# A change to a kernel

A Trainium2 kernel in raw Bass. Each change is traced through the code before it is run; then its result is given, and at the end why.

## The inputs

From the reference program:

~~~python
kernel_name = 'mk_recurrent_d2_jaxref_r8_56ee85'
~~~

The reference program's inputs, by name, type and shape:

~~~text
L0_attn_x: float32 [4, 1024, 128]
L0_attn_Wq: float32 [128, 128]
L0_attn_Wk: float32 [128, 128]
L0_attn_Wv: float32 [128, 128]
L0_attn_Wproj: float32 [128, 128]
L0_attn_lq1: float32 [8]
L0_attn_lk1: float32 [8]
L0_attn_lq2: float32 [8]
L0_attn_lk2: float32 [8]
L0_ffn_w_gate: float32 [352, 128]
L0_ffn_w_up: float32 [352, 128]
L0_ffn_w_down: float32 [128, 352]
L1_attn_Wq: float32 [128, 128]
L1_attn_Wk: float32 [128, 128]
L1_attn_Wv: float32 [128, 128]
L1_attn_Wo: float32 [128, 128]
L1_attn_norm_const: float32 [1, 16, 1, 1]
L1_ffn_wg: float32 [8, 128]
L1_ffn_w1: float32 [8, 256, 128]
L1_ffn_w3: float32 [8, 256, 128]
L1_ffn_w2: float32 [8, 128, 256]
~~~

## The kernel

This version passes the check below. Parts that the changes do not touch are left out, as marked.

~~~python
import math
from contextlib import ExitStack, contextmanager
import numpy as np
import concourse.bass as bass
from concourse import mybir
F32 = mybir.dt.float32
F16 = mybir.dt.float16
U32 = mybir.dt.uint32
ALU = mybir.AluOpType
ACT = mybir.ActivationFunctionType
AX = mybir.AxisListType
ds = bass.ds
P = 128
BATCH, T, C = 4, 1024, 128
TILES = BATCH * T // P
# ... lines 16 to 39 left out
ROW = C + 1
# ... lines 41 to 55 left out
def bcast(ap, axis, n):
    wide = ap.unsqueeze(axis)
    shape = list(wide.shape)
    shape[axis] = n
    return wide.broadcast_to(shape)
def once(eng, sem, count):
    if not (isinstance(count, int) and count <= 0):
        eng.wait_ge(sem, count)
# ... lines 64 to 67 left out
        def sb(name, cols, dt=F32):
            return ctx.enter_context(nc.sbuf_tensor(f"{label}_{name}", [P, cols], dt))[:, :]
        def bank(name, banks=1, dt=F32):
            return ctx.enter_context(nc.psum_tensor(f"{label}_{name}", [P, banks * (512 if dt == F32 else 1024)], dt))[:, :]
        def sem(name):
            sems.append(nc.alloc_semaphore(name=f"{label}_{name}"))
            return sems[-1]
# ... lines 75 to 77 left out
def load_x(eng, io, m, b, start=0, end=KB):
    src = io["L0_attn_x"].rearrange("b (t p) c -> b p t c", p=P)[b]
    dst = m.x[:, b * T:(b + 1) * T].rearrange("p (t c) -> p t c", c=C)
    return eng.dma_start(dst[:, start:end], src[:, start:end])
def project_phase(nc, io, m):
    with phase(nc, "project") as (sb, bank, sem), ExitStack() as ctx:
# ... lines 84 to 119 left out
        summed, rooted, rrms_made = (sem(n) for n in ("summed", "rooted", "rrms_made"))
# ... lines 121 to 125 left out
        qk_psum = qkv4[:, :, 0:2 * C].rearrange("p t (h d) -> p t h d", d=HD)
        part = [[x.rearrange("p (h s d) -> p h s d", s=4, d=HD) for x in pair] for pair in parts]
        rot_h = [x.rearrange("p (h d) -> p h d", d=HD) for x in rot]
        def rope(half, at):
            r = m.rope[:, half * GT * HD:(half + 1) * GT * HD].rearrange("p (t k) -> p t k", k=HD)
            return bcast(r[:, :, at:at + HD // 2], 2, 2 * HQK)
        def halves(x):
            return x.rearrange("p (t n d) -> p t n d", t=GT, d=HD // 2)
        def run(eng, body, after=lambda u: None):
# ... lines 135 to 147 left out
        def _(dve):
            def body(a, b, c, d):
# ... lines 150 to 156 left out
                if a:
                    g, odd = a
                    once(dve, normed, g)
# ... lines 160 to 172 left out
                if c:
                    g, odd = c
                    dve.wait_ge(turned, g + 1)
                    once(dve, k_low, g)
                    cs = qcos.rearrange("p (t w h s d) -> p t w h s d", t=GT, w=2, s=2, d=HD // 2)
                    sn = qsin.rearrange("p (t w h s d) -> p t w h s d", t=GT, w=2, s=2, d=HD // 2)
                    for w in range(2):
                        r = rot[w].rearrange("p (t h s d) -> p t h s d", t=GT, s=2, d=HD // 2)
                        nc.vector.tensor_tensor(r[:, :, :, 0], cs[:, :, w, :, 0], sn[:, :, w, :, 1], ALU.add)
                        ins = nc.vector.tensor_tensor(r[:, :, :, 1], cs[:, :, w, :, 1], sn[:, :, w, :, 0], ALU.subtract)
                    ins.then_inc(rotated, 1)
                if a:
# ... lines 185 to 188 left out
                    once(dve, xn_saved[odd], (g - odd) * 8)
                    once(dve, x_turned, g - 1)
# ... lines 191 to 194 left out
                if b:
                    g, odd = b
                    dve.wait_ge(squared, 2 * g + 2)
                    nc.vector.tensor_reduce(ssum, sq.rearrange("p (n d) -> p n d", d=HD), AX.X, ALU.add).then_inc(summed, 1)
                if b:
# ... lines 200 to 203 left out
                    for h in range(2):
                        dve.wait_ge(v_kept[h], g + 1)
                        tiles = slice(h * GT // 2, (h + 1) * GT // 2)
                        ins = nc.vector.tensor_tensor(qkn.rearrange("p (t h d) -> p t h d", t=GT, d=HD)[:, tiles], qk_psum[:, tiles],
                                                      bcast(rrms.rearrange("p (t h) -> p t h", t=GT)[:, tiles], 3, HD), ALU.mult)
                        ins.then_inc(half_normed[h], 1)
            def centre_values():
                value_w = m.att_w[:, 2 * P:3 * P].rearrange("p (h d) -> p h d", d=2 * HD)
                dve.wait_ge(att_in, 16)
                nc.vector.tensor_reduce(v_sum, value_w, AX.X, ALU.add).then_inc(v_summed, 1)
                dve.wait_ge(v_summed, 1)
                nc.vector.scalar_tensor_tensor(out=value_w, in0=bcast(v_sum, 2, 2 * HD), scalar=-1.0 / (2 * HD), in1=value_w,
                                               op0=ALU.mult, op1=ALU.add).then_inc(v_centred, 1)
# ... lines 217 to 270 left out
        def _(pool):
            def body(a, b, c, d):
                if c:
                    g, odd = c
                    pool.wait_ge(q_high, g + 1)
                    nc.gpsimd.tensor_tensor(part[odd][0][:, :, 2:4], bcast(rot_h[0], 2, 2), part[odd][0][:, :, 0:2],
                                            ALU.subtract).then_inc(q_low, 1)
                    pool.wait_ge(k_high, g + 1)
                    nc.gpsimd.tensor_tensor(part[odd][1][:, :, 1::2], bcast(rot_h[1], 2, 2), part[odd][1][:, :, 0::2],
# ... lines 280 to 293 left out
        def _(act):
# ... lines 295 to 300 left out
            def body(a, b, c, d):
# ... lines 302 to 306 left out
                if b:
                    g, odd = b
                    for h in range(2):
                        act.wait_ge(qkv_made[h], g + 1)
                        tiles = slice(h * GT // 2, (h + 1) * GT // 2)
                        nc.scalar.activation(sq.rearrange("p (t c) -> p t c", t=GT)[:, tiles], qkv4[:, tiles, 0:2 * C],
                                             ACT.Square).then_inc(squared, 1)
                        dst = m.v[:, ds((g - odd) * (T // 2), T)].rearrange("p (w t d) -> p t w d", w=PAIRS, d=C // PAIRS)
                        nc.scalar.activation(dst[:, odd * GT + h * GT // 2:odd * GT + (h + 1) * GT // 2],
                                             qkv4[:, tiles, 2 * C:3 * C].rearrange("p t (w d) -> p t w d", d=C // PAIRS),
                                             ACT.Copy).then_inc(v_kept[h], 1)
                if c:
                    g, odd = c
                    act.wait_ge(rotated, g + 1)
                    nc.scalar.activation(part[odd][0][:, :, 0:2], bcast(rot_h[0], 2, 2), ACT.Copy).then_inc(q_high, 1)
                if b:
                    g, odd = b
                    act.wait_ge(summed, g + 1)
                    nc.scalar.activation(sroot, ssum, ACT.Sqrt, bias=m.eps_rms[:, 0:1], scale=1.0 / HD).then_inc(rooted, 1)
                if c:
                    g, odd = c
                    nc.scalar.activation(part[odd][1][:, :, 0::2], bcast(rot_h[1], 2, 2), ACT.Copy).then_inc(k_high, 1)
# ... lines 329 to 344 left out
        def _(pe):
# ... lines 346 to 348 left out
            def turn_quads(group, quads):
                g, odd = group
                for q in quads:
                    if q >= 2:
                        pe.wait_ge(qk_kept[q - 2], g + 1)
                    else:
                        once(pe, qk_kept[q + 2], g)
# ... lines 356 to 360 left out
            def body(a, b, c, d):
                if b:
# ... lines 363 to 366 left out
                    for h in range(2):
                        once(pe, half_normed[h], g)
                        once(pe, v_kept[h], g)
                        for j in range(h * GT // 2, (h + 1) * GT // 2):
                            ins = nc.tensor.matmul(qkv4[:, j, 0:3 * C], xn_t[odd][:, j * P:(j + 1) * P],
                                                   m.att_w[:, 0:3 * C], start=True, stop=True)
# ... lines 373 to 380 left out
                if a:
# ... lines 382 to 385 left out
                    once(pe, xt_kept, g)
# ... lines 387 to 395 left out
            def after(u):
# ... lines 397 to 400 left out
                once(pe, w_kept, j)
# ... lines 402 to 422 left out
def fp4_part(nc, dve, part, src, buf, out, floor, steps, count):
# ... lines 424 to 433 left out
    if part == 2:
        return nc.vector.scalar_tensor_tensor(out=outb, in0=blocks, scalar=-FP4_SHRINK, in1=bcast(inverse, 2, BLK),
# ... lines 436 to 439 left out
    if part == 4:
        return nc.vector.scalar_tensor_tensor(out=out, in0=power, scalar=FP4_BASE, in1=out, op0=ALU.add,
                                              op1=ALU.add).then_inc(steps[4], 1)
    if part == 5:
        return nc.vector.scalar_tensor_tensor(out=out, in0=power, scalar=FP4_BASE, in1=out, op0=ALU.add,
                                              op1=ALU.subtract).then_inc(steps[5], 1)
    return nc.vector.tensor_tensor(outb, outb, bcast(scale, 2, BLK), ALU.mult)
def attention_phase(nc, io, m):
    with phase(nc, "attend") as (sb, bank, sem), ExitStack() as ctx:
# ... lines 449 to 465 left out
        ty = sb("down_tanh", P)
# ... lines 467 to 488 left out
        hq_made, h_turned, h_kept, down_made, ty_made, g_made = (
            sem(n) for n in ("hq_made", "h_turned", "h_kept", "down_made", "ty_made", "g_made"))
# ... lines 491 to 494 left out
        for k in range(STEPS):
            if k % PERIOD == GATE:
                ORDER.append(("gate", k // PERIOD))
# ... lines 498 to 520 left out
        def _(sp):
# ... lines 522 to 525 left out
            def clear(a):
                sp.dma_start(blank[ds(a, 1)].rearrange("a p r c -> (a p) r c"), bcast(zeros, 1, BLANK)).then_inc(slots_blank, 16)
# ... lines 528 to 539 left out
        def _(pool):
            def stage_v(it, slot):
# ... lines 542 to 545 left out
                else:
                    by = bcast(bcast(m.lam, 1, QUADS), 1, KB).broadcast_to([P, KB, QUADS, 2 * HD])
# ... lines 548 to 558 left out
            def square_heads(it):
                once(pool, head_var_made, it)
# ... lines 561 to 563 left out
            def quad(it, slot, last=False, heads_of=None):
                for u, (qc, segs) in enumerate(UNITS):
                    k = slot * NU + u
                    if u == 3 and not last:
                        once(pool, pv_made[NU - 1], 2 * it + slot)
# ... lines 569 to 592 left out
        def _(act):
            def exp(it, k, pair):
# ... lines 595 to 598 left out
                else:
                    once(act, pv_made[NU + u - PROBS // 2], 2 * it + slot)
# ... lines 601 to 604 left out
            def place(it, n):
                k, tick = divmod(n, 4)
                if (i := at_tile(n, GATE, 0)) is not None:
                    act.wait_ge(gate_made, 4 * it + i + 1)
                    nc.scalar.activation(th, buffer("gate", i)[:, 0:INNER], ACT.Tanh, scale=0.5).then_inc(th_made, 1)
                if k < STEPS and tick in (1, 3):
                    exp(it, k, tick // 2)
                if (i := at_tile(n, DOWN + 1, 0)) is not None:
                    act.wait_ge(down_made, 4 * it + i + 1)
                    nc.scalar.activation(ty, ps_f[:, 0:P], ACT.Tanh, scale=0.25).then_inc(ty_made, 1)
# ... lines 615 to 621 left out
        def _(dve):
            def divide_o(it, slot, qc):
# ... lines 624 to 628 left out
                nc.vector.tensor_tensor(dst, maps[:, :, 0:2 * HD], bcast(rden, 2, 2 * HD), ALU.mult).then_inc(o_divided[qc], 1)
                if slot == 1:
                    dve.wait_ge(o_divided[qc], 2 * it + 2)
                    both = m.ao[:, ds(it * AO + qc * NOB * 2 * HD, NOB * 2 * HD)].rearrange("p (c d) -> p c d", d=2 * HD)
                    nc.vector.tensor_tensor(both, dst, o_scaled[qc].rearrange("p (c d) -> p c d", d=2 * HD),
                                            ALU.add).then_inc(o_joined[qc], 1)
# ... lines 635 to 638 left out
            def place(it, n):
# ... lines 640 to 645 left out
                if n == 1:
                    dve.wait_ge(x_turned, it + 1)
                    once(dve, up_made, 4 * it)
                    nc.vector.tensor_copy(xq_t, (ps_f if isinstance(it, int) and it == 0 else buffer("x", 0))[:, 0:GN]).then_inc(xt_kept, 1)
                if (i := at_tile(n, GATE, 2)) is not None:
                    dve.wait_ge(th_made, 4 * it + i + 1)
                    nc.vector.scalar_tensor_tensor(out=h, in0=th, scalar=1.0, in1=buffer("gate", i)[:, 0:INNER], op0=ALU.add,
                                                   op1=ALU.mult).then_inc(u_made, 1)
                if (i := at_tile(n, GATE, 3)) is not None:
                    dve.wait_ge(u_made, 4 * it + i + 1)
                    dve.wait_ge(up_made, 4 * it + i + 1)
                    nc.vector.tensor_tensor(h, h, buffer("gate", i)[:, QC:QC + INNER], ALU.mult).then_inc(h_made, 1)
# ... lines 658 to 668 left out
                if (i := at_tile(n, DOWN + 1, 2)) is not None:
                    dve.wait_ge(ty_made, 4 * it + i + 1)
                    nc.vector.scalar_tensor_tensor(out=m.g0[:, ds(it * GN + i * P, P)], in0=ty, scalar=1.0, in1=ps_f[:, 0:P],
                                                   op0=ALU.add, op1=ALU.mult).then_inc(g_made, 1)
# ... lines 673 to 679 left out
                if n == LATE:
                    dve.wait_ge(head_squared, it + 1)
                    nc.vector.tensor_reduce(m.head_var[:, ds(it * NH, NH)], head_sq.rearrange("p (n d) -> p n d", d=2 * HD),
                                            AX.X, ALU.add).then_inc(head_var_made, 1)
            nc.vector.tensor_tensor(lam_prod, m.lam_in[:, 0:2 * HD], m.lam_in[:, 2 * HD:4 * HD], ALU.mult).then_inc(lam_step, 1)
            dve.wait_ge(lam_step, 1)
            nc.vector.tensor_reduce(lam_sum, lam_prod.rearrange("p (a d) -> p a d", d=HD), AX.X, ALU.add).then_inc(lam_step, 1)
            dve.wait_ge(act_small, 1)
            nc.vector.tensor_scalar(norm_exp, norm_exp, 1.0, None, ALU.add).then_inc(norm_step, 1)
# ... lines 689 to 693 left out
            nc.vector.tensor_scalar(m.lam, lam_exp[:, 1:2], lam_exp[:, 0:1], -LAMBDA_INIT, ALU.subtract, ALU.add).then_inc(lam_step, 1)
            mask = m.block_mask.rearrange("p (h d) -> p h d", d=HD)
            nc.vector.tensor_tensor(mask, mask, bcast(norm_div, 2, HD), ALU.mult)
            run(dve, place)
        @block.tensor
        def _(pe):
            def wait_free(it, *use):
# ... lines 701 to 707 left out
                elif user[0] == "gate":
                    once(pe, h_made, 4 * it + user[1] + 1)
                else:
                    once(pe, exp_made[user[1] % NU][user[2]], 2 * it + user[1] // NU + 1)
# ... lines 712 to 734 left out
            def values(it, k):
# ... lines 736 to 739 left out
                if segs[0][0] == 0:
                    if qc >= 1:
                        pe.wait_ge(o_kept[qc - 1], 2 * it + slot + 1)
                    else:
                        once(pe, o_kept[NQC - 1], 2 * it + slot)
# ... lines 745 to 754 left out
            def gate(it, i):
                pe.wait_ge(xt_kept, it + 1)
                wait_free(it, "gate", i)
                nc.tensor.matmul(buffer("gate", i)[:, 0:INNER], xq_t[:, i * P:(i + 1) * P], m.gu_w[:, 0:INNER], start=True,
                                 stop=True).then_inc(gate_made, 1)
            def up(it, i):
                nc.tensor.matmul(buffer("gate", i)[:, QC:QC + INNER], xq_t[:, i * P:(i + 1) * P], m.gu_w[:, INNER:2 * INNER],
                                 start=True, stop=True).then_inc(up_made, 1)
            def turn_hidden(it, i):
                pe.wait_ge(hq_made, 4 * it + i + 1)
                once(pe, g_made, 4 * it + i)
# ... lines 766 to 774 left out
            def place(it, n):
                k, tick = divmod(n, 4)
                first = isinstance(it, int) and it == 0
                if k < STEPS:
# ... lines 779 to 783 left out
                    if tick == 0:
                        if alone:
                            gate(it, k // PERIOD)
# ... lines 787 to 808 left out
def linear_phase(nc, io, m):
    with phase(nc, "linear") as (sb, bank, sem), ExitStack() as ctx:
# ... lines 811 to 816 left out
        prod = sb("gated", T)
# ... lines 818 to 820 left out
        qk_sq = sb("qk_square", HT * 2 * C)
        qk = sb("qk1", TB * 2 * C)
# ... lines 823 to 830 left out
        before, earlier = sb("tokens_before", P), sb("experts_before", EXPERTS * EXPERTS)
# ... lines 832 to 841 left out
        after = sb("next_expert", BODIES, U32)
# ... lines 843 to 846 left out
        y_turned, proj_made, gated, x1_made = (sem(n) for n in ("y_turned", "proj_made", "gated", "x1_made"))
# ... lines 848 to 869 left out
        qk_tile = qk.rearrange("p (t c) -> p t c", c=2 * C)
        batch = lambda x, u: x[:, u * T:(u + 1) * T]
        row = lambda c, t: m.rows[c][:, t * ROW:(t + 1) * ROW]
        token = lambda t: m.rows[0][:, t * ROW:t * ROW + C]
        def run(eng, turn):
            for u in range(BATCH):
                turn(u, heads=u + 2 < BATCH, tokens=u + 1 < BATCH, result=u >= 1)
        def bank_pair(part):
            return c4[:, (part % 2) * HT:(part % 2 + 1) * HT]
        def head_norm(eng, u):
            for w in range(PAIRS):
                src = batch(m.ao, u)[:, w * NOB * 2 * HD:(w + 1) * NOB * 2 * HD].rearrange("p (c d) -> p c d", d=2 * HD)
                rec = hrstd[:, u * NH + w * NOB:u * NH + (w + 1) * NOB]
                ins = eng.tensor_tensor(by_pair[:, :, w], src, bcast(rec, 2, 2 * HD), ALU.mult)
# ... lines 884 to 886 left out
        def _(sp):
# ... lines 888 to 891 left out
            for u in range(BATCH):
                for h in range(2):
                    sp.wait_ge(normed[h], u + 1)
                once(sp, row_copied, 16 * u)
                sp.dma_start(rows[1][:, u * TB:(u + 1) * TB, 0:C],
                             rows[0][:, u * TB:(u + 1) * TB, 0:C]).then_inc(row_copied, 16)
# ... lines 898 to 905 left out
        def _(dve):
# ... lines 907 to 910 left out
            def turn_heads(u):
                dve.wait_ge(head_normed, u + 1)
                once(dve, proj_made, u)
                nc.vector.transpose(y_t, y).then_inc(y_turned, 1)
            def gate(u):
                dve.wait_ge(proj_made, u + 1)
                nc.vector.scalar_tensor_tensor(out=prod, in0=ps_f, scalar=0.25, in1=batch(m.g0, u), op0=ALU.mult,
                                               op1=ALU.mult).then_inc(gated, 1)
                dve.wait_ge(gated, u + 1)
                nc.vector.tensor_tensor(batch(m.x, u), batch(m.x, u), prod, ALU.add).then_inc(x1_made, 1)
# ... lines 921 to 930 left out
            def norm_terms(u):
                dve.wait_ge(sdev_made, u + 1)
                once(dve, normed[1], u)
# ... lines 934 to 940 left out
            def first_choice(u):
# ... lines 942 to 944 left out
                then(nc.vector.tensor_tensor(grid(hot1), grid(logit), bcast(top1, 2, EXPERTS), ALU.is_equal), u, 2)
                then(nc.vector.tensor_tensor(hot1, hot1, order, ALU.mult), u, 3)
                then(nc.vector.tensor_reduce(code, grid(hot1), AX.X, ALU.max), u, 4)
                then(nc.vector.tensor_tensor(grid(hot1), grid(order), bcast(code, 2, EXPERTS), ALU.is_equal), u, 5)
            def second_logits(u):
                then(nc.vector.scalar_tensor_tensor(out=rest, in0=hot1, scalar=-3.0e38, in1=logit, op0=ALU.mult, op1=ALU.add), u, 6)
                then(nc.vector.tensor_reduce(top2, grid(rest), AX.X, ALU.max), u, 7)
                nc.vector.tensor_tensor(m.gap[:, u * TB:(u + 1) * TB], top2, top1, ALU.subtract)
                then(nc.vector.tensor_tensor(grid(hot2), grid(rest), bcast(top2, 2, EXPERTS), ALU.is_equal), u, 8)
            def second_choice(u):
                then(nc.vector.tensor_tensor(hot2, hot2, order, ALU.mult), u, 9)
                then(nc.vector.tensor_reduce(code, grid(hot2), AX.X, ALU.max), u, 10)
                then(nc.vector.tensor_tensor(grid(hot2), grid(order), bcast(code, 2, EXPERTS), ALU.is_equal), u, 11)
                once(dve, rank_made, u)
                nc.vector.tensor_tensor(hot[:, 0:LG], hot1, hot2, ALU.add).then_inc(hot_made, 1)
            def norm_sums(u, part):
                dve.wait_ge(qk_squared[part], u + 1)
                nc.vector.tensor_reduce(nsum, qk_sq.rearrange("p (n d) -> p n d", d=HD), AX.X, ALU.add).then_inc(nsum_made[part], 1)
            def norm_qk(u, part):
# ... lines 964 to 966 left out
                if part == 0:
                    once(dve, q_turned, u)
                dve.wait_ge(v_kept[part], u + 1)
                dst = qk_tile[:, part * HT:(part + 1) * HT].rearrange("p t (h d) -> p t h d", d=HD)
                nc.vector.scalar_tensor_tensor(out=dst, in0=bcast(nrec.rearrange("p (t h) -> p t h", t=HT), 3, HD), scalar=1e12,
                                               in1=bank_pair(part)[:, :, 0:2 * C].rearrange("p t (h d) -> p t h d", d=HD),
# ... lines 973 to 976 left out
            def place_pairs(u):
                dve.wait_ge(rank_made, u + 1)
                then(nc.vector.tensor_tensor(grid(place), grid(ps_b[:, 512:512 + LG]), bcast(reached, 1, TB), ALU.add), u, 12)
                nc.vector.tensor_tensor(reached, reached, ps_b[:, 512 + LG:512 + LG + EXPERTS], ALU.add)
                nc.vector.tensor_tensor(hot1, hot1, place, ALU.mult)
                then(nc.vector.tensor_tensor(hot2, hot2, place, ALU.mult), u, 13)
                nc.vector.tensor_reduce(slot1, grid(hot1), AX.X, ALU.add)
                then(nc.vector.tensor_reduce(slot2, grid(hot2), AX.X, ALU.add), u, 14)
                for c, slot in enumerate((slot1, slot2)):
                    ins = nc.vector.tensor_scalar(m.slot_index[u][c], slot, 0.0, None, ALU.add)
                ins.then_inc(index_made, 1)
            def list_tiles(g):
# ... lines 989 to 997 left out
                next(nc.vector.tensor_scalar(n_tiles, n_tiles, P / 2 - 0.5, 1.0 / P, ALU.add, ALU.mult), 6)
                next(nc.vector.tensor_scalar(n_tiles, n_tiles, ROUND_MAGIC, ROUND_MAGIC, ALU.add, ALU.subtract), 1)
                nc.vector.tensor_scalar(unused, n_tiles, -1.0, float(ROOM[g]), ALU.mult, ALU.add)
                next(nc.vector.tensor_tensor(by8(lead), by8(earlier), bcast(n_tiles, 1, EXPERTS), ALU.mult), 2)
                next(nc.vector.tensor_reduce(first, by8(lead), AX.X, ALU.add), 3)
                next(nc.vector.tensor_tensor(end, first, n_tiles, ALU.add), 4)
                next(nc.vector.tensor_tensor(sel, by8(tile_nof[:, 0:n * EXPERTS]), bcast(end, 1, n), ALU.is_ge), 5)
                next(nc.vector.tensor_reduce(tile_exp[:, at:at + n], sel, AX.X, ALU.add), 7)
                nc.vector.tensor_tensor(sel, sel, bcast(unused, 1, n), ALU.mult).then_inc(lists_made, 1)
                dve.wait_ge(lists_made, 4 * g + 1)
                nc.vector.tensor_reduce(shift_sum[:, 0:n], sel, AX.X, ALU.add).then_inc(lists_made, 1)
                dve.wait_ge(lists_made, 4 * g + 2)
                nc.vector.scalar_tensor_tensor(out=m.tile_place[:, at:at + n], in0=shift_sum[:, 0:n], scalar=float(START[g]),
                                               in1=by8(tile_nof[:, 0:n * EXPERTS])[:, :, 0], op0=ALU.add,
                                               op1=ALU.add).then_inc(lists_made, 2)
            def spell_bodies():
# ... lines 1014 to 1017 left out
                nc.vector.tensor_reduce(word, by_body, AX.X, ALU.add)
                nc.vector.tensor_tensor(carry, by_body[:, :, BODY - 2], by_body[:, :, BODY - 1], ALU.add).then_inc(words_made, 1)
# ... lines 1020 to 1022 left out
                nc.vector.scalar_tensor_tensor(out=word[:, 1:BODIES], in0=carry[:, 0:BODIES - 1], scalar=float(EXPERTS) ** (2 - BODY),
                                               in1=word[:, 1:BODIES], op0=ALU.mult, op1=ALU.add).then_inc(words_made, 1)
# ... lines 1025 to 1052 left out
            gate(0), turn_heads(1), stat(0), norm_terms(0)
            def turn(u, heads=True, tokens=True, result=True):
                first_choice(u)
                if result:
# ... lines 1057 to 1061 left out
                if tokens:
                    gate(u + 1)
# ... lines 1064 to 1066 left out
                if tokens:
                    stat(u + 1)
                norm_qk(u, 2)
                if tokens:
# ... lines 1071 to 1078 left out
                if not tokens:
# ... lines 1080 to 1084 left out
        def _(pool):
# ... lines 1086 to 1092 left out
            for c in range(2):
                nc.gpsimd.iota(m.rows[c].bitcast(U32).rearrange("p (t c) -> p t c", c=ROW)[:, :, C], pattern=[[2 * P, TILES]],
# ... lines 1095 to 1109 left out
            def turn(u, heads=True, tokens=True, result=True):
# ... lines 1111 to 1125 left out
        def _(act):
# ... lines 1127 to 1141 left out
            def square_qk(u, part):
# ... lines 1143 to 1145 left out
                else:
                    once(act, nsum_made[PARTS - 1], u)
                nc.scalar.activation(qk_sq.rearrange("p (t c) -> p t c", t=HT), bank_pair(part)[:, :, 0:2 * C],
                                     ACT.Square).then_inc(qk_squared[part], 1)
                nc.scalar.activation(v[:, part * HT * P:(part + 1) * HT * P].rearrange("p (t c) -> p t c", t=HT),
                                     bank_pair(part)[:, :, 2 * C:3 * C], ACT.Copy).then_inc(v_kept[part], 1)
# ... lines 1152 to 1160 left out
            def keep_s(u):
                act.wait_ge(s_made, u + 1)
                nc.scalar.activation(batch(m.s1, u), ps_b, ACT.Copy).then_inc(s_kept, 1)
# ... lines 1164 to 1166 left out
            def turn(u, heads=True, tokens=True, result=True):
                square_qk(u, 1)
                root_qk(u, 1)
                if result:
# ... lines 1171 to 1173 left out
                if tokens:
                    dev(u + 1)
                square_qk(u, 3)
                if tokens:
# ... lines 1178 to 1180 left out
                if tokens:
# ... lines 1182 to 1184 left out
                if tokens:
# ... lines 1186 to 1190 left out
        def _(pe):
            def project(u):
                pe.wait_ge(y_turned, u + 1)
                once(pe, route[0], u)
# ... lines 1195 to 1213 left out
            def project_qkv(u, part):
                if part >= 2:
                    pe.wait_ge(qk_normed[part - 2], u + 1)
                else:
                    once(pe, qk_normed[PARTS + part - 2], u)
                for j in range(HT):
                    tile = part * HT + j
                    ins = nc.tensor.matmul(bank_pair(part)[:, j, 0:3 * C], xt[:, tile * P:(tile + 1) * P], m.att_w[:, 4 * P:7 * P],
                                           start=True, stop=True)
                ins.then_inc(qkv_made[part], 1)
            def count_ranks(u):
                pe.wait_ge(hot_made, u + 1)
                once(pe, s_kept, u)
                rank = ps_b[:, 512:512 + LG + EXPERTS]
                nc.tensor.matmul(rank, before16, hot, start=True, stop=False)
                for j in range(1, TB + 1):
                    ins = nc.tensor.matmul(rank[:, j * EXPERTS:LG + EXPERTS], ones16, hot[:, 0:LG + EXPERTS - j * EXPERTS],
                                           start=False, stop=j == TB)
                ins.then_inc(rank_made, 1)
            def multiply_kv(u, part):
                pe.wait_ge(qk_normed[part], u + 1)
                pe.wait_ge(v_kept[part], u + 1)
                if part == 0:
                    once(pe, s_kept, u)
                for j in range(part * HT, (part + 1) * HT):
                    ins = nc.tensor.matmul(ps_b[:, 0:P], v[:, j * P:(j + 1) * P], qk_tile[:, j, C:2 * C],
                                           start=j == 0, stop=j == TB - 1)
                if part == PARTS - 1:
                    ins.then_inc(kv_made, 1)
            def turn_q(u):
                pe.wait_ge(kvo_kept, u + 1)
                pe.wait_ge(route[13], u + 1)
                for j in range(TB):
                    ins = nc.tensor.transpose(ps_b[:, j * P:(j + 1) * P], qk_tile[:, j, 0:C], m.ident)
                ins.then_inc(q_turned, 1)
            def multiply_kvo(u):
                pe.wait_ge(kv_masked, u + 1)
                nc.tensor.matmul(ps_b[:, P:2 * P], kv, m.att_w[:, 7 * P:8 * P], start=True, stop=True).then_inc(kvo_made, 1)
            def attend(u):
                pe.wait_ge(qt_kept, u + 1)
                for j in range(TB):
                    ins = nc.tensor.matmul(ps_b[:, j * P:(j + 1) * P], q_t[:, j * P:(j + 1) * P], kvo, start=True, stop=True)
                ins.then_inc(s_made, 1)
            pe.wait_ge(const_made, 6)
            project(0)
            turn_x(0)
            route_logits(0), project_qkv(0, 0)
            def turn(u, heads=True, tokens=True, result=True):
                if tokens:
                    project(u + 1)
                project_qkv(u, 1)
                if result:
                    attend(u - 1)
                project_qkv(u, 2)
                count_ranks(u)
                project_qkv(u, 3)
                for part in range(PARTS - 1):
                    multiply_kv(u, part)
                if tokens:
                    turn_x(u + 1)
                    route_logits(u + 1)
                multiply_kv(u, PARTS - 1)
                if tokens:
                    project_qkv(u + 1, 0)
                multiply_kvo(u)
                turn_q(u)
            run(pe, turn)
            attend(BATCH - 1)
def expert_phase(nc, io, out, m):
    with phase(nc, "expert") as (sb, bank, sem), ExitStack() as ctx:
        SB = BODY
        TT = 4
        HANDS, LINE = TILES // TT, 4
        AMID = 2
        EARLY = 7
        gap_exp, w_1, w_2 = sb("gap_exp", TILES), sb("weight1", TILES), sb("weight2", TILES)
        x_in = m.x_pairs
        x_t = [sb(f"x_t{i}", P) for i in range(3)]
        th, silu = [sb(f"tanh{i}", EI) for i in range(3)], [sb(f"silu{i}", EI) for i in range(3)]
        act_e, act_t = [sb(f"hidden{i}", EI) for i in range(3)], [sb(f"hidden_t{i}", EI) for i in range(2)]
        y_out = [sb(f"y_out{i}", TRIO * P) for i in range(2)]
# ... lines 1295 to 1301 stand in the diff
        weigh_go, rows_scattered, spare_made = sem("weigh_go"), sem("rows_scattered"), sem("spare_made")
        x_loaded = [sem(f"x_loaded{i}") for i in range(2)]
        x_turned, xt_kept, h_made, th_made, silu_made, a_made, a_turned, at_kept, y_made, y_kept = (
            [sem(f"{n}{i}") for i in range(SB)] for n in (
                "x_turned", "xt_kept", "h_made", "th_made", "silu_made", "a_made", "a_turned", "at_kept", "y_made", "y_kept"))
        goal_kept, goal_set, y_sent = ([sem(f"{n}{i}") for i in range(2)] for n in ("goal_kept", "goal_set", "y_sent"))
        y_loaded, weighed, summed, ty_made, gated, scaled, res_made, stored = (
            [sem(f"{n}{k}") for k in range(LINE)] for n in (
                "y_loaded", "weighed", "summed", "ty_made", "gated", "scaled", "res_made", "stored"))
        send_go = sem("send_go")
        y_v = m.outputs[SPARE:SPARE + 2 * BATCH * T].rearrange("(n p) c -> p n c", p=P)
        out_v = out.rearrange("b (t p) c -> p (b t) c", p=P)
        by_tile = lambda x: x.rearrange("p (t c) -> p t c", c=C)
        x_tile = lambda s: x_in[s // TRIO][:, s % TRIO * ROW:s % TRIO * ROW + C]
        choice = lambda k, w: y_in[k % LINE].rearrange("p (t w c) -> p t w c", w=2, c=C)[:, :, w]
        tile = lambda x, k, j: x[k % LINE][:, j * P:(j + 1) * P]
        tokens = lambda x, k: x[:, k * TT * P:(k + 1) * TT * P]
        def run(eng, pairs, rest):
            pairs(0, first=True)
            with eng.Fori(1, BODIES - AMID) as b:
                pairs(b)
            for n in range(AMID):
                b = BODIES - AMID + n
                pairs(b, last=b == BODIES - 1, hands=(2 * n, 2 * n + 1))
            rest(BODIES - 1)
        ends = range(2 * AMID, HANDS)
        block = ctx.enter_context(nc.Block())
        @block.sync
        def _(sp):
            def load_next(b, wait_rows=False):
                for i in range(2):
                    sp.wait_ge(x_turned[TRIO * i + TRIO - 1], b + 1)
                    sp.wait_ge(goal_kept[i], b + 1)
                    if wait_rows and i == 0:
                        sp.wait_ge(rows_scattered, 16 * 2 * (TB - SOON))
                    for s in range(TRIO * i, TRIO * i + TRIO):
                        load_tile(sp, m, s, BODY * (b + 1) + s).then_inc(x_loaded[i], 16)
            def load_y(k):
                once(sp, summed[k % LINE], k // LINE)
# ... lines 1341 to 1347 stand in the diff
                load_next(b)
            load_next(CROSS - 1, wait_rows=True)
            load_next(CROSS)
            for i in range(2):
                sp.wait_ge(y_sent[i], 16 * TRIO * ((-(-SLOTS[0] // TRIO) + 1 - i) // 2))
            load_y(0), load_y(1)
            load_next(CROSS + 1)
            load_y(2), load_y(3)
# ... lines 1356 to 1366 stand in the diff
            for k in range(LINE):
                sp.wait_ge(y_loaded[k], 16 * HANDS // LINE)
                sp.wait_ge(stored[k], 16 * HANDS // LINE)
        @block.gpsimd
        def _(pool):
            def send(b, i):
                pool.wait_ge(goal_kept[i], b + 1)
                once(pool, y_sent[i], 16 * TRIO * b)
                pool.sem_inc(send_go, 1)
                nc.gpsimd.tensor_copy(goal_now[i], goal[:, ds(BODY * b + TRIO * i, TRIO)]).then_inc(goal_set[i], 1)
                pool.wait_ge(goal_set[i], b + 1)
                for j in range(TRIO):
                    pool.wait_ge(y_kept[TRIO * i + j], b + 1)
# ... lines 1380 to 1393 stand in the diff
                for i in range(2):
                    n = 2 * b + i
                    scatter_rows(pool, m, later[n * len(later) // (2 * EARLY):(n + 1) * len(later) // (2 * EARLY)], rows_scattered)
                    send(b, i)
            with pool.Fori(EARLY, BODIES - 1) as b:
# ... lines 1399 to 1411 stand in the diff
                c = s % 3
                dve.wait_ge(th_made[s], b + 1)
                nc.vector.scalar_tensor_tensor(out=silu[c], in0=th[c], scalar=1.0, in1=ps_h[c][:, 0:EI], op0=ALU.add,
                                               op1=ALU.mult).then_inc(silu_made[s], 1)
                dve.wait_ge(silu_made[s], b + 1)
                nc.vector.tensor_tensor(act_e[c], silu[c], ps_h[c][:, EI:2 * EI], ALU.mult).then_inc(a_made[s], 1)
            def keep_goal(b, i):
                once(dve, x_loaded[i], 16 * TRIO * b)
                nc.vector.tensor_tensor(goal[:, ds(BODY * b + TRIO * i, TRIO)],
                                        x_in[i].bitcast(U32).rearrange("p (j c) -> p j c", c=ROW)[:, :, C],
                                        spare[:, TRIO * i:TRIO * (i + 1)], ALU.max).then_inc(goal_kept[i], 1)
            def keep_y(b, s):
                dve.wait_ge(y_made[s], b + 1)
                if s % TRIO == 0:
                    once(dve, y_sent[s // TRIO], 16 * TRIO * b)
                nc.vector.tensor_copy(y_out[s // TRIO][:, s % TRIO * P:(s % TRIO + 1) * P], ps_y[:, 0:P]).then_inc(y_kept[s], 1)
            def weighted_sum(k):
                dve.wait_ge(y_loaded[k % LINE], 16 * (k // LINE + 1))
                dve.wait_ge(weighed[k % LINE], k // LINE + 1)
                for j in range(TT):
                    ins = nc.vector.scalar_tensor_tensor(out=tile(y_sum, k, j), in0=choice(k, 1)[:, j],
                                                         scalar=w_2[:, k * TT + j:k * TT + j + 1], in1=choice(k, 0)[:, j],
                                                         op0=ALU.mult, op1=ALU.add)
                ins.then_inc(summed[k % LINE], 1)
            def finish(k):
                dve.wait_ge(ty_made[k % LINE], k // LINE + 1)
# ... lines 1438 to 1446 stand in the diff
                        keep_goal(b, s // TRIO)
                    activate(b, s)
                    if s >= 2:
                        keep_y(b, s - 2)
                    elif not first:
                        keep_y(b - 1, SB + s - 2)
# ... lines 1453 to 1468 stand in the diff
            nc.vector.reciprocal(w_1, w_1).then_inc(weigh_go, 1)
            dve.wait_ge(weigh_go, 3)
            nc.vector.tensor_tensor(w_2, gap_exp, w_1, ALU.mult).then_inc(weigh_go, 1)
            dve.wait_ge(weigh_go, 4)
            dve.wait_ge(spare_made, 1)
            run(dve, pairs, rest)
        @block.scalar
        def _(act):
            def keep_x(b, s):
                act.wait_ge(x_turned[s], b + 1)
                nc.scalar.activation(x_t[s % 3], ps_x[s % 2][:, 0:P], ACT.Copy).then_inc(xt_kept[s], 1)
            def keep_a(b, s):
                act.wait_ge(a_turned[s], b + 1)
                nc.scalar.activation(act_t[s % 2], ps_a[s % 2][:, 0:EI], ACT.Copy).then_inc(at_kept[s], 1)
            def weigh(k):
                act.wait_ge(weigh_go, 4)
                act.wait_ge(y_loaded[k % LINE], 16 * (k // LINE + 1))
                for j in range(TT):
                    t = k * TT + j
                    ins = nc.scalar.activation(choice(k, 0)[:, j], choice(k, 0)[:, j], ACT.Copy, scale=w_1[:, t:t + 1])
                ins.then_inc(weighed[k % LINE], 1)
            def gate(k):
                act.wait_ge(summed[k % LINE], k // LINE + 1)
                nc.scalar.activation(ty[k % LINE], y_sum[k % LINE], ACT.Tanh, scale=0.25).then_inc(ty_made[k % LINE], 1)
            def pairs(b, first=False, last=False, hands=()):
                for s in range(SB):
                    act.wait_ge(h_made[s], b + 1)
                    nc.scalar.activation(th[s % 3], ps_h[s % 3][:, 0:EI], ACT.Tanh, scale=0.5).then_inc(th_made[s], 1)
                    if s + 2 < SB:
                        keep_x(b, s + 2)
                    elif not last:
                        keep_x(b + 1, s + 2 - SB)
                    if s >= 1:
                        keep_a(b, s - 1)
                    elif not first:
                        keep_a(b - 1, SB - 1)
                    if hands:
                        if s in (0, 2):
                            weigh(hands[s // 2])
                        if s in (2, 4):
                            gate(hands[s // 2 - 1])
# ... lines 1510 to 1518 stand in the diff
            run(act, pairs, rest)
        @block.tensor
        def _(pe):
            def turn_x(b, s):
                if s % TRIO == 0:
                    once(pe, x_loaded[s // TRIO], 16 * TRIO * b)
                if s >= 2:
                    pe.wait_ge(xt_kept[s - 2], b + 1)
                else:
                    once(pe, xt_kept[SB + s - 2], b)
                nc.tensor.transpose(ps_x[s % 2][:, 0:P], x_tile(s), m.ident).then_inc(x_turned[s], 1)
            def up(b, s, expert):
                pe.wait_ge(xt_kept[s], b + 1)
                if s >= 3:
                    pe.wait_ge(a_made[s - 3], b + 1)
                else:
                    once(pe, a_made[SB + s - 3], b)
                nc.tensor.matmul(ps_h[s % 3], x_t[s % 3], m.w13[:, ds(expert * (2 * EI), 2 * EI)], start=True,
                                 stop=True).then_inc(h_made[s], 1)
            def turn_a(b, s):
                pe.wait_ge(a_made[s], b + 1)
                if s >= 2:
                    pe.wait_ge(at_kept[s - 2], b + 1)
                else:
                    once(pe, at_kept[SB + s - 2], b)
                for c in range(2):
                    ins = nc.tensor.transpose(ps_a[s % 2][:, c * P:(c + 1) * P], act_e[s % 3][:, c * P:(c + 1) * P], m.ident)
                ins.then_inc(a_turned[s], 1)
            def down(b, s, expert):
                pe.wait_ge(at_kept[s], b + 1)
                if s >= 1:
                    pe.wait_ge(y_kept[s - 1], b + 1)
                else:
                    once(pe, y_kept[SB - 1], b)
                for c in range(2):
                    ins = nc.tensor.matmul(ps_y[:, 0:P], act_t[s % 2][:, c * P:(c + 1) * P],
                                           m.w2[:, ds(expert * EI + c * P, P)], start=c == 0, stop=c == 1)
                ins.then_inc(y_made[s], 1)
            def experts(b):
                word = pe.value_load(m.body_experts[0:1, ds(b, 1)], min_val=0, max_val=EXPERTS ** (SB + 3) - 1)
                known = {}
                def expert(i):
                    if i not in known:
                        known[i] = (word >> (3 * i)) & (EXPERTS - 1)
                    return known[i]
                return expert
            def pairs(b, first=False, last=False, hands=()):
                expert = experts(b)
                for s in range(SB):
                    if s >= 1:
                        up(b, s, expert(s + 2))
                    if s + 2 < SB:
                        turn_x(b, s + 2)
                    elif not last:
                        turn_x(b + 1, s + 2 - SB)
                    if s >= 1:
                        turn_a(b, s - 1)
                    elif not first:
                        turn_a(b - 1, SB - 1)
                    if s >= 2:
                        down(b, s - 2, expert(s))
                    elif not first:
                        down(b - 1, SB + s - 2, expert(s))
                if not last:
                    up(b + 1, 0, expert(SB + 2))
            def rest(b):
                expert = experts(b)
                turn_a(b, SB - 1)
                for s in (SB - 2, SB - 1):
                    down(b, s, expert(s + 2))
            for s in range(2):
                turn_x(0, s)
            up(0, 0, experts(0)(2))
            run(pe, pairs, rest)
def build(nc, io, out):
    with ExitStack() as ctx:
        def sb(name, cols, dt=F32, ctx=ctx):
            return ctx.enter_context(nc.sbuf_tensor(name, [P, cols], dt))[:, :]
        m = Memory()
        m.slots = nc.dram_tensor("slots", (PLACES * P, ROW), F32, kind="Internal").ap()
        m.outputs = nc.dram_tensor("expert_outputs", (SPARE + 2 * BATCH * T, C), F32, kind="Internal").ap()
# ... lines 1600 to 1615 left out
        m.s1, m.gap = sb("attn1_out", BATCH * T), sb("logit_gap", TILES)
# ... lines 1617 to 1632 left out
def laid_out(given):
    subs = [given[n].reshape(PAIRS, QUADS, 2, HD, C).transpose(0, 2, 1, 3, 4).reshape(C, C).T
            for n in ("L0_attn_Wq", "L0_attn_Wk")]
    proj = given["L0_attn_Wproj"].T.reshape(PAIRS, QUADS, 2 * HD, C).transpose(1, 0, 2, 3).reshape(C, C)
    att = [*subs, given["L0_attn_Wv"].T, proj, *(given[n].T for n in ("L1_attn_Wq", "L1_attn_Wk", "L1_attn_Wv", "L1_attn_Wo"))]
    up = np.concatenate([given["L1_ffn_w1"], given["L1_ffn_w3"]], axis=1)
    down = given["L1_ffn_w2"].reshape(EXPERTS, C, EI // P, P)
    return {"att_w_laid": np.concatenate(att, axis=1), "w13_laid": up.transpose(2, 0, 1).reshape(C, EXPERTS * 2 * EI),
            "w2_laid": down.transpose(3, 0, 2, 1).reshape(P, EXPERTS * EI), "wg_laid": given["L1_ffn_wg"].T}
def kernel(**inputs):
# ... lines 1643 to 1655 left out
    out = nc.dram_tensor("out", (BATCH, T, C), F32, kind="ExternalOutput").ap()
    build(nc, io, out)
    return run_bass_kernel_spmd(nc, [arrays], core_ids=[0]).results[0]["out"]
~~~

## The check

Each version is built for the chip and then run in the instruction-level simulator with its race detector on. The run must end, and the outputs must be finite and agree with the reference within bounds. A version can fail by a data race, a semaphore race, a deadlock, NaN or inf, wrong values, a read of memory that it has not written, or a refusal by the build. The simulator fills memory that was never written with NaN and refuses most reads of bytes that still belong to an earlier tile. The race detector takes semaphore waits and drains, with what follows from them, as order. Queue order serves between TensorE's matmuls and transposes, except in the row-tile case below; on another engine it does not order a compute instruction's write after an earlier compute instruction's read, whatever the distance. It also counts as data races, when nothing orders them, two engines on one PSUM bank and 32-partition quadrant, reads included; two matmuls from different row tiles of one tiling mode into one bank and quadrant; and two Pool instructions in which different Q7 cores both read or both write the same 16 partitions, the cores being counted from each operand's start partition. A wait on an engine's compute instruction covers its earlier compute instructions. Most reads of SBUF or PSUM bytes last written under another tensor's name are refused, padding included.

## Change 1, to the kernel above

~~~diff
--- before.py
+++ after.py
@@ -1295,7 +1295,8 @@
         goal, spare = sb("goal", sum(SLOTS), U32), sb("spare_row", BODY, U32)
         goal_now = [sb(f"goal_now{i}", TRIO, U32) for i in range(2)]
         y_in = [sb(f"y_in{k}", 2 * TT * P) for k in range(LINE)]
-        y_sum, ty, res = ([sb(f"{n}{k}", TT * P) for k in range(LINE)] for n in ("y_sum", "y_tanh", "result"))
+        y_sum, ty = ([sb(f"{n}{k}", TT * P) for k in range(LINE)] for n in ("y_sum", "y_tanh"))
+        res = [sb(f"result{k}", TT * P) for k in range(HANDS)]
         ps_h = [bank(f"ps_h{i}") for i in range(3)]
         ps_x, ps_a = ([bank(f"{n}{i}") for i in range(2)] for n in ("ps_x", "ps_a"))
         ps_y = bank("ps_y")
@@ -1341,7 +1342,7 @@
                 sp.dma_start(by_tile(y_in[k % LINE]), y_v[:, 2 * k * TT:2 * (k + 1) * TT]).then_inc(y_loaded[k % LINE], 16)
             def store(k):
                 sp.wait_ge(res_made[k % LINE], k // LINE + 1)
-                sp.dma_start(out_v[:, k * TT:(k + 1) * TT], by_tile(res[k % LINE])).then_inc(stored[k % LINE], 16)
+                sp.dma_start(out_v[:, k * TT:(k + 1) * TT], by_tile(res[k])).then_inc(stored[k % LINE], 16)
             CROSS = SLOTS[0] // BODY
             load_next(0)
             with sp.Fori(1, CROSS - 1) as b:
@@ -1356,11 +1357,10 @@
             for b in range(CROSS + 2, BODIES - 1):
                 load_next(b)
             load_y(4), load_y(5)
-            store(0), store(1)
             for i in range(2):
                 sp.wait_ge(y_sent[i], 16 * TRIO * BODIES)
             load_y(6), load_y(7)
-            for k in range(2, HANDS):
+            for k in range(HANDS):
                 store(k)
             for i in range(2):
                 sp.wait_ge(x_loaded[i], 16 * TRIO * (BODIES - 1))
@@ -1380,14 +1380,9 @@
                     pool.sem_inc(send_go, 1)
                     pool.indirect_dma_start(m.outputs, bass.IndirectOffsetOnAxis(goal_now[i][:, j:j + 1], 0),
                                             y_out[i][:, j * P:(j + 1) * P], None).then_inc(y_sent[i], 16)
-            def weigh(k):
-                pool.wait_ge(weigh_go, 4)
-                pool.wait_ge(y_loaded[k % LINE], 16 * (k // LINE + 1))
-                nc.gpsimd.tensor_tensor(choice(k, 0), choice(k, 0), bcast(w_1[:, k * TT:(k + 1) * TT], 2, C),
-                                        ALU.mult).then_inc(weighed[k % LINE], 1)
             def add_x(k):
                 pool.wait_ge(scaled[k % LINE], k // LINE + 1)
-                nc.gpsimd.tensor_tensor(res[k % LINE], res[k % LINE], tokens(m.x, k), ALU.add).then_inc(res_made[k % LINE], 1)
+                nc.gpsimd.tensor_tensor(res[k], res[k], tokens(m.x, k), ALU.add).then_inc(res_made[k % LINE], 1)
             nc.gpsimd.iota(spare, pattern=[[P, BODY]], base=0, channel_multiplier=1).then_inc(spare_made, 1)
             later = [(t, c) for t in range(FIRST * TB + SOON, TILES) for c in range(2)]
             for b in range(EARLY):
@@ -1399,13 +1394,9 @@
                 for i in range(2):
                     send(b, i)
             send(BODIES - 1, 0)
-            add_x(0), add_x(1)
             send(BODIES - 1, 1)
-            add_x(2), add_x(3)
-            weigh(5)
-            add_x(4), add_x(5)
-            weigh(7)
-            add_x(6), add_x(7)
+            for k in range(2 * AMID):
+                add_x(k)
         @block.vector
         def _(dve):
             def activate(b, s):
@@ -1438,9 +1429,11 @@
                 nc.vector.scalar_tensor_tensor(out=y_sum[k % LINE], in0=ty[k % LINE], scalar=1.0, in1=y_sum[k % LINE], op0=ALU.add,
                                                op1=ALU.mult).then_inc(gated[k % LINE], 1)
                 dve.wait_ge(gated[k % LINE], k // LINE + 1)
-                once(dve, stored[k % LINE], 16 * (k // LINE))
-                nc.vector.scalar_tensor_tensor(out=res[k % LINE], in0=y_sum[k % LINE], scalar=0.25, in1=tokens(m.s1, k),
+                nc.vector.scalar_tensor_tensor(out=res[k], in0=y_sum[k % LINE], scalar=0.25, in1=tokens(m.s1, k),
                                                op0=ALU.mult, op1=ALU.mult).then_inc(scaled[k % LINE], 1)
+                if k in ends:
+                    dve.wait_ge(scaled[k % LINE], k // LINE + 1)
+                    nc.vector.tensor_tensor(res[k], res[k], tokens(m.x, k), ALU.add).then_inc(res_made[k % LINE], 1)
             def pairs(b, first=False, last=False, hands=()):
                 for s in range(SB):
                     if s % TRIO == 0:
@@ -1453,16 +1446,15 @@
                     if hands:
                         if s in (1, 3):
                             weighted_sum(hands[s // 2])
-                        if s in (3, 5):
+                        if s in (3, 5) and hands[s // 2 - 1] < 2 * AMID - 1:
                             finish(hands[s // 2 - 1])
             def rest(b):
                 for s in (SB - 2, SB - 1):
                     keep_y(b, s)
-                for k in ends:
-                    weighted_sum(k)
-                    if k % 2 == 1:
-                        finish(k - 1)
-                        finish(k)
+                finish(2 * AMID - 1)
+                for k in ends[::2]:
+                    weighted_sum(k), weighted_sum(k + 1)
+                    finish(k), finish(k + 1)
             dve.wait_ge(weigh_go, 1)
             nc.vector.tensor_scalar(w_1, gap_exp, 1.0, None, ALU.add).then_inc(weigh_go, 1)
             dve.wait_ge(weigh_go, 2)
@@ -1510,9 +1502,8 @@
             def rest(b):
                 keep_a(b, SB - 1)
                 for k in ends[::2]:
-                    weigh(k)
-                    gate(k)
-                    gate(k + 1)
+                    weigh(k), weigh(k + 1)
+                    gate(k), gate(k + 1)
             for s in range(2):
                 keep_x(0, s)
             nc.scalar.activation(gap_exp, m.gap, ACT.Exp).then_inc(weigh_go, 1)
~~~

### Trace

1. The diff in order.
   - Hunk 1: `res` grows from LINE = 4 buffers to HANDS = TILES // TT = 8, named result0..7; `y_sum` and `ty` stay at four.
   - Hunk 2: `store(k)` reads `res[k]`; its wait stays on `res_made[k % LINE]`.
   - Hunk 3: SP no longer stores 0 and 1 before the final `y_sent` waits; all eight stores follow `load_y(7)`.
   - Hunk 4: Pool's `weigh` is removed; `add_x` works on `res[k]`.
   - Hunk 5: Pool runs `add_x` for k = 0..3 only, after both last sends.
   - Hunk 6: DVE `finish` writes `res[k]`, drops the wait on `stored`, and for k in `ends` = 4..7 adds `m.x` itself, incrementing `res_made[k % LINE]`.
   - Hunk 7: `finish(3)` moves from the last body to `rest`; the ends run in pairs.
   - Hunk 8: ACT weighs all of 4..7.

2. Space and names. Each `res` is 512 fp32, 2 KiB per partition, so growth is 4 × 2 KiB = 8 KiB. The total cannot be formed, since other allocations are left out. Each `res[k]` is first written by `finish(k)` with `out=res[k]` and only then read under that name, so no unwritten read arises.

3. Does dropping the `stored` wait expose `res`? `finish(4)` used to overwrite the buffer that `store(0)` was reading. Now it writes `res[4]`, a different tensor, and each `res[k]` is stored once. The final `sp.wait_ge(stored[k], 16 * HANDS // LINE)` asks for 32, which is both DMAs in full. Two DMAs do share a semaphore, which the Trainium skill's DMA page warns about for intermediate values, but no intermediate value is waited on. Closed.

4. The weighing moved to ACT. `weigh(5)` waits `y_loaded[1] >= 32`. `load_y(5)` was issued after `once(sp, summed[k % LINE], k // LINE)`, that is `summed[1] >= 1`, so the old reads of `y_in[1]` are complete. `ins.then_inc(weighed[k % LINE], 1)` gives one increment per hand, and `weighted_sum(5)` waits `weighed[1] >= 2`: one from `weigh(1)`, one from `weigh(5)`, both now on ACT and in order. The operands are SBUF, with a [P, 1] scale from `w_1`. Closed.

5. Reuse of `y_sum` on DVE. `finish(0)` reads `y_sum[0]` in its `scaled` instruction, and `weighted_sum(4)` overwrites it. Queue order does not order that write after that read, so a wait is needed. `finish(1)` comes later with `dve.wait_ge(gated[k % LINE], k // LINE + 1)`, and a wait on an engine's compute instruction covers its earlier compute instructions. For k = 3, the read in `finish(3)` is followed by `finish(4)` and its gated wait before `weighted_sum(7)` writes `y_sum[3]`. For k = 1 and 2, the gated wait in `finish(2)` or `finish(3)` serves. `gate(4)` rewrites `ty[0]` after `summed[0] >= 2`, an increment made after `finish(0)` and the waits that cover it. `gate(7)` waits `summed[3] >= 2`, and the waits in `finish(4)` and `finish(5)` precede that increment. Closed.

6. Does any engine wait in a circle?
   - Body BODIES-2 has hands (0, 1): `finish(0)` at s = 3 and `finish(1)` at s = 5, both below 3.
   - The last body has hands (2, 3): at s = 3 `hands[0]` = 2 passes `< 3`; at s = 5 `hands[1]` = 3 does not, and `rest` runs it once.
   - SP's `load_y(4)` to `load_y(7)` wait for `summed[0..3] >= 1`, all met inside those two bodies. The final `y_sent` waits need only `keep_y` in `rest`, which precedes `finish(3)`.
   - ACT's `weigh(6)`, `weigh(7)` need `load_y(6)`, `load_y(7)`, which no longer sit near any store.
   No cycle.

7. DVE's new add: `dve.wait_ge(scaled[k % LINE], k // LINE + 1)` with k = 4 waits `scaled[0] >= 2`, both increments being DVE's own, in order. The add then reads `res[4]` after its writer has completed. Pool's `add_x(0)` waits `scaled[0] >= 1`; the first increment is `finish(0)`'s, and the second comes later on the same engine. Closed.

8. `res_made` now has two incrementing engines. For index 0: Pool's `add_x(0)` does `.then_inc(res_made[k % LINE], 1)`, and so does DVE's `finish(4)`. SP's `store(0)` waits `res_made[0] >= 1`, and `store(4)` waits `>= 2`. Is `finish(4)` held until `add_x(0)` has completed?
   - `finish(4)` waits `ty_made[0] >= 2`, from `gate(4)`, which waits `summed[0] >= 2`.
   - `weighted_sum(4)` waits `y_loaded[0] >= 32` and `weighed[0] >= 2`.
   - `load_y(4)` waits `summed[0] >= 1`, a DVE increment.
   - `weigh(4)` waits `weigh_go` and `y_loaded`.
   None of these depends on `add_x(0)`. The waits on Pool's sends concern `y_sent`; `add_x(0)` is issued after `send(BODIES - 1, 1)`, so even a completed last send does not cover it.

9. Did anything order them before the change? Earlier every `res_made` increment came from Pool's `add_x`, and `finish(4)` also waited `stored[0] >= 16`, which followed `store(0)` and so `add_x(0)`. The diff removes that wait and splits the increments between engines.

10. Consequence by hand. Pool starts `add_x(0)` only after `send(BODIES - 1, 1)`, which needs `y_kept[5]` of the last body, made by DVE in `rest`. DVE goes on to `finish(3)`, `weighted_sum(4)`, `weighted_sum(5)`, `finish(4)`. Nothing stops DVE's increment from being the one that takes `res_made[0]` from 0 to 1. `store(0)` could then pass with `res[0]` lacking `m.x`, and its read would be unordered with Pool's write. The same holds for indices 1, 2 and 3 (`add_x(1)` against `finish(5)`, and so on). For the second-trip stores the value 2 needs both increments, so those are sound.

11. Weighing. The certain fault is the wait `res_made[k % LINE] >= 1` for k = 0..3, which unordered increments from Pool and DVE can each meet; it holds on every schedule, since no path orders the two. A data race on `res[0..3]`, or output short of `m.x`, is the possible sequel when DVE runs ahead. Space and the other handoffs show nothing. The forecast is a semaphore race on `res_made`.

Verdict before the run: it fails with a semaphore race (chance of passing: 5 in 100).

### Result

The version failed with a semaphore race.

~~~text
SemaphoreRace: DVE (I-6279) increments semaphore 195:expert_res_made0 from 1 to 2 and is not ordered after SP (I-5578)'s wait for it >= 1, which can be met by Pool (I-6018) (incremented it to 1) and also by this update: on hardware the wait may pass after either.
~~~

## Trying a fix

Steps 8 to 10 found it: I-6018 is Pool's `add_x(0)`, I-6279 is DVE's add in `finish(4)`, and I-5578 is the wait in `store(0)` on semaphore 195, `res_made[0]`. Each engine needs its own counter; DVE's adds can count on `scaled`, which DVE alone increments.

~~~diff
--- before.py
+++ after.py
@@ -1342,5 +1342,8 @@
                 sp.dma_start(by_tile(y_in[k % LINE]), y_v[:, 2 * k * TT:2 * (k + 1) * TT]).then_inc(y_loaded[k % LINE], 16)
             def store(k):
-                sp.wait_ge(res_made[k % LINE], k // LINE + 1)
+                if k in ends:
+                    sp.wait_ge(scaled[k % LINE], k // LINE + 2)
+                else:
+                    sp.wait_ge(res_made[k % LINE], 1)
                 sp.dma_start(out_v[:, k * TT:(k + 1) * TT], by_tile(res[k])).then_inc(stored[k % LINE], 16)
             CROSS = SLOTS[0] // BODY
@@ -1434,5 +1437,5 @@
                 if k in ends:
                     dve.wait_ge(scaled[k % LINE], k // LINE + 1)
-                    nc.vector.tensor_tensor(res[k], res[k], tokens(m.x, k), ALU.add).then_inc(res_made[k % LINE], 1)
+                    nc.vector.tensor_tensor(res[k], res[k], tokens(m.x, k), ALU.add).then_inc(scaled[k % LINE], 1)
             def pairs(b, first=False, last=False, hands=()):
                 for s in range(SB):
~~~

Each `res_made` now gets one increment, from Pool. Each `scaled` gets three, all from DVE: `finish(k - 4)`, then the scaling and the add of `finish(k)`. The late stores wait for 3; Pool's wait for 1 and DVE's for 2 precede or are counted before the later increments. No semaphore or buffer is added. The main risk is the count of three, or a race elsewhere that the first message hid; the order traced in steps 3 to 7 makes that unlikely. Chance of passing: 90 in 100.

The patched version passed the check.

The pass confirms that counting DVE's adds on `scaled` removes the semaphore race for all four indices, and that the count of three is met. The two edits ran together, so neither is proven alone, and the patched version was not run on a chip. The patch cures the fault: each counter has one incrementing engine. The try's "Each engine needs its own counter" is stricter than the rule, since a shared counter also serves where DVE's increment is ordered after SP's wait or after Pool's increment. It adds no wait beyond the store's own, gives up no part of the change, and leaves no other printed place to mend.

## Why change 1 failed

The deciding rule is that of a wait for at least a count: an increment that it did not count, but that could also meet it, must be ordered after the wait, or after the increments that it counted. DVE's increment of `res_made[0]`, the second that this semaphore got in the failing run, was ordered after neither.

In the original kernel all `res_made` increments came from Pool, and DVE's `once(dve, stored[k % LINE], 16 * (k // LINE))` held `finish(4)` behind `store(0)`. The change removed both.

A chip could be harmed: by the code, DVE's increment could release `store(0)` while `res[0]` still lacks `m.x`. That order was not run.

The trace in hindsight. Step 8 decided it, and step 9 names what had ordered the two increments.

Two side statements are false, both in step 6. It says the final waits "need only `keep_y` in `rest`": they need Pool's sends, and `y_sent[0]` depends on `keep_y` calls that run in `pairs`. It also says that `load_y(6)` and `load_y(7)` "no longer sit near any store": all eight stores follow them directly, and what holds is that no store precedes them. Its finding of no cycle stands.

Step 10's order, DVE first, was not run; in the failing run Pool came first. The sequel it and step 11 name, `store(0)` reading `res[0]` unordered with Pool's add, is absent from the patched version, where `res_made[0]` has only `add_x(0)`'s increment. That version's pass also settles in the simulator the closures on `y_sum` reuse and the ACT weighing, which it keeps.

To carry over. When part of a job moves to a second engine but both halves keep incrementing one semaphore, check that each later increment is ordered after the earlier wait it could also meet, or after the increments which that wait counted, especially if a removed buffer-reuse wait had been giving that order.
